# A change to a kernel

A Trainium2 kernel in Tile. Each change is traced through the code before it is run; then its result is given, and at the end why.

## The inputs

From the reference program:

~~~python
kernel_name = 'mk_macaron_d4_jaxref_r8_82cc13'
~~~

The reference program's inputs, by name, type and shape:

~~~text
L0_attn_x: float32 [2, 512, 256]
L0_attn_q_w: float32 [256, 256]
L0_attn_k_w: float32 [256, 256]
L0_attn_v_w: float32 [256, 256]
L0_attn_g_w: float32 [256, 256]
L0_attn_out_w: float32 [256, 256]
L0_attn_fc1_w: float32 [256, 1024]
L0_attn_fc1_b: float32 [1024]
L0_attn_fc2_w: float32 [1024, 256]
L0_attn_fc2_b: float32 [256]
L0_attn_retn_norm_w: float32 [256]
L0_attn_final_norm_w: float32 [256]
L0_ffn_wg_router: float32 [32, 256]
L0_ffn_w_gate: float32 [32, 256, 176]
L0_ffn_w_up: float32 [32, 256, 176]
L0_ffn_w_down: float32 [32, 176, 256]
L0_ffn_ws_gate: float32 [256, 352]
L0_ffn_ws_up: float32 [256, 352]
L0_ffn_ws_down: float32 [352, 256]
L1_attn_Wq: float32 [256, 256]
L1_attn_bq: float32 [256]
L1_attn_Wk: float32 [256, 256]
L1_attn_bk: float32 [256]
L1_attn_Wv: float32 [256, 256]
L1_attn_bv: float32 [256]
L1_attn_Wo: float32 [256, 256]
L1_attn_bo: float32 [256]
L1_attn_Wi: float32 [256, 1]
L1_attn_bi: float32 [1]
L1_ffn_weight: float32 [256, 256]
L1_ffn_bias: float32 [256]
L2_attn_W_in: float32 [256, 1288]
L2_attn_conv_w: float32 [768, 4]
L2_attn_conv_b: float32 [768]
L2_attn_dt_bias: float32 [8]
L2_attn_A_log: float32 [8]
L2_attn_D_param: float32 [8]
L2_attn_norm_w: float32 [512]
L2_attn_W_out: float32 [512, 256]
L2_ffn_wg: float32 [256, 8]
L2_ffn_W: float32 [8, 256, 256]
L2_ffn_b: float32 [8, 256]
L3_attn_in_proj_w: float32 [256, 8512]
L3_attn_conv_w: float32 [4352, 4]
L3_attn_conv_b: float32 [4352]
L3_attn_dt_bias: float32 [64]
L3_attn_A_log: float32 [64]
L3_attn_D_param: float32 [64]
L3_attn_norm_w: float32 [4096]
L3_attn_out_proj_w: float32 [4096, 256]
L3_ffn_gate_w: float32 [8, 256]
L3_ffn_w1: float32 [8, 256, 176]
L3_ffn_w2: float32 [8, 176, 256]
L3_ffn_w3: float32 [8, 256, 176]
L3_ffn_sw1: float32 [256, 176]
L3_ffn_sw2: float32 [176, 256]
L3_ffn_sw3: float32 [256, 176]
~~~

## The kernel

This version passes the check below. Parts that the changes do not touch are left out, as marked.

~~~python
from contextlib import ExitStack, contextmanager, nullcontext
from functools import partial
from itertools import groupby
import numpy as np
import concourse.bass as bass
import concourse.tile as tile
from concourse import mybir
F32 = mybir.dt.float32
AF = mybir.ActivationFunctionType
ALU = mybir.AluOpType
AX = mybir.AxisListType
I32 = mybir.dt.int32
PSUM = bass.MemoryType.PSUM
DRAM = bass.MemoryType.DRAM
P = 128
B, S, D = 2, 512, 256
T = B * S
NC = T // P
CB = S // P
KD = D // P
EPS = 1e-5
NH, DH = 16, 16
WCOLS = 3072
_CST = {}
def _const_array():
    p = np.arange(P)[:, None]
    f = np.arange(P)[None, :]
    parts = {
# ... lines 29 to 38 left out
    at, out = 0, []
# ... lines 40 to 45 left out
def _retention_tables():
# ... lines 47 to 52 left out
    norm = np.sqrt(np.cumsum(np.exp(i * decay), 0))
# ... lines 54 to 56 left out
    for base in (cos, sin * sign):
        rows = [(base[:, None, :] * g[:, :, None]).reshape(S, D) for g in (qf, kf)]
# ... lines 59 to 62 left out
class Net:
    def __init__(self, ctx, tc, a, out):
# ... lines 65 to 67 left out
        self.dram = ctx.enter_context(tc.tile_pool(name="hbm", bufs=1, space=DRAM))
        self.turn, self.calls = 0, 0
# ... lines 70 to 89 left out
    def row(self, name, n=D, pool=None):
        t = (pool or self.keep).tile([P, n], F32, name="row_" + name)
        self.nc.gpsimd.dma_start(t, self.a[name].partition_broadcast(P))
        return t
# ... lines 94 to 97 left out
    def evac(self, out, in_):
        self.turn ^= 1
        if self.turn:
# ... lines 101 to 104 left out
    def in_order(self, tail, engines=("PE", "Activation", "DVE", "Pool")):
        traced = self.nc.cur_bb.bb.instructions
        last = traced[-1]
        yield
        start = next(k for k in reversed(range(len(traced))) if traced[k] is last) + 1
        for i in traced[start:]:
            e = i.engine.name
            if e in engines:
                if e in tail:
                    self.tc.add_manual_dep(
                        i,
                        tail[e].name,
                        mybir.DependencyInfo(mybir.DependencyClass.NoSync, mybir.DependencyReason.DATA),
                        reason="in_order",
                    )
                tail[e] = i
    def rsqrt(self, out, in_, scale=1.0):
        self.nc.scalar.activation(out, in_, AF.Sqrt, bias=self.eps, scale=scale)
        self.nc.vector.reciprocal(out, out)
    def settle(self, b):
        if b in self.pending:
            self.pending.pop(b)()
# ... lines 127 to 130 left out
    def transpose_tokens(self, src, dst, psum, half):
        for k in range(KD):
            ps = psum.tile([P, S], F32, tag="mm", name="ps_tr")
            for j in range(CB):
                self.nc.tensor.transpose(
                    ps[:, j * P : (j + 1) * P], src[:, j, k * P : (k + 1) * P], self.ident
                )
            self.evac(dst[:, k, half * S : (half + 1) * S], ps)
    def moments(self, pool, b):
        nc = self.nc
        self.settle(b)
        st = pool.tile([P, CB, 6], F32, name=f"ln_st{b}")
        mv = pool.tile([P, CB, 2], F32, name=f"ln_mv{b}")
        for cc in range(CB):
# ... lines 145 to 147 left out
    def layernorm(self, pool, xn, b):
        nc = self.nc
        mv = self.moments(pool, b)
        rstd = pool.tile([P, CB], F32, name=f"ln_rstd{b}")
        nc.gpsimd.tensor_scalar(rstd, mv[:, :, 1], EPS, None, ALU.add)
        nc.gpsimd.tensor_tensor(rstd, rstd, self.mhalf, ALU.pow)
        for cc in range(CB):
            c = b * CB + cc
            nc.vector.tensor_scalar(
                xn[:, cc, :], self.x[:, c, :], mv[:, cc, 0:1], rstd[:, cc : cc + 1], ALU.subtract, ALU.mult
            )
# ... lines 159 to 169 stand in the diff
        nc.scalar.activation(out, h, AF.Square)
        nc.vector.tensor_reduce(r, out, AX.X, ALU.add)
        self.rsqrt(r, r, scale=1.0 / D)
        for c in range(NC):
            nc.vector.scalar_tensor_tensor(out[:, c, :], h[:, c, :], r[:, c : c + 1], w, ALU.mult, ALU.mult)
# ... lines 175 to 194 left out
    def logits(self, pool, psum, xT, wT, e):
        lg = pool.tile([P, NC, e], F32, name="lg")
        ps = psum.tile([P, NC, e], F32, tag="mm", name="ps_lg")
        for c in range(NC):
            for k in range(KD):
                self.nc.tensor.matmul(
                    ps[:, c, :], xT[:, k, c * P : (c + 1) * P], wT[:, k, :], start=(k == 0), stop=(k == KD - 1)
# ... lines 202 to 204 left out
    def router_weights(self, pool, psum, hbm, e):
        nc = self.nc
        w = pool.tile([e, D], F32, name="router")
        nc.sync.dma_start(w, hbm)
        wT = pool.tile([P, KD, e], F32, name="routerT")
        ps = psum.tile([P, KD, e], F32, tag="mm", name="ps_rt")
        for k in range(KD):
# ... lines 212 to 230 stand in the diff
        acc = [psA.tile([P, 2, D], F32, tag="acc", name=f"acc{i}") for i in range(2)]
        def front(gv, uv, bw):
            pg = psM.tile([P, S], F32, tag="mm", name="pg")
            pu = psM.tile([P, S], F32, tag="mm", name="pu")
            for ps, wv in ((pg, gv), (pu, uv)):
                for k in range(KD):
                    nc.tensor.matmul(ps[:bw], wv[:, k, :], xT[:, k, cols], start=(k == 0), stop=(k == KD - 1))
            s = work.tile([P, S], F32, tag="s", name="s")
            h = work.tile([P, S], F32, tag="h", name="h")
            nc.scalar.activation(s[:bw], pg[:bw], AF.Silu)
            nc.vector.scalar_tensor_tensor(h[:bw], s[:bw], scale, pu[:bw], ALU.mult, ALU.mult)
            return h
        def back(h, dv, bw, first, last):
            for tc_ in range(CB):
                nc.tensor.matmul(
                    acc[tc_ // 2][:, tc_ % 2, :],
                    h[:bw, tc_ * P : (tc_ + 1) * P],
                    dv,
# ... lines 249 to 253 left out
        for n, (gv, uv, dv, bw) in enumerate(blocks):
            h = front(gv, uv, bw)
            if pending is not None:
                back(*pending)
            pending = (h, dv, bw, n == 0, n == len(blocks) - 1)
        back(*pending)
        for i in range(2):
            c0 = half * CB + 2 * i
            nc.vector.tensor_tensor(self.x[:, c0 : c0 + 2, :], self.x[:, c0 : c0 + 2, :], acc[i], ALU.add)
    def comb_transposed(self, pool, psum, comb, groups):
        ct = pool.tile([8, groups, T], F32, name="combT")
        for g in range(groups):
            for half in range(B):
                ps = psum.tile([8, S], F32, tag="mm", name="ps_ct")
# ... lines 268 to 271 left out
                self.evac(ct[:, g, half * S : (half + 1) * S], ps)
        return ct
    def slot_lists(self, sb, tp, psM, mask, e, n, cap, r):
        nc = self.nc
        LO, CT = 32, 32
        HI = n // LO
        ET = CT // HI
        NG = e // (ET * P // CT)
# ... lines 280 to 283 left out
        pos = psM.tile([P, NC + 1, e], F32, tag="mm", name="ps_pos")
# ... lines 285 to 288 left out
        row = tp.tile([P, NC, e], F32, name="sl_row")
        for c in range(NC):
            nc.vector.tensor_tensor_scan(row[:, c, :], self.ones[:, :e], mask[:, c, :], 0.0, ALU.mult, ALU.add)
        nc.vector.tensor_tensor(row, row, first.unsqueeze(2).to_broadcast([P, NC, e]), ALU.add)
        full = sb.tile([P, 1], F32, name="sl_full")
        nc.vector.tensor_reduce(full, pos[:, NC, :], AX.X, ALU.max)
# ... lines 295 to 322 left out
        ps = psM.tile([P, NG, LO, ET], F32, tag="mm", name="ps_sl")
# ... lines 324 to 343 left out
        pt = psM.tile([P, NG, P // 4], F32, tag="mm", name="ps_slt")
# ... lines 345 to 351 left out
        get = sb.tile([P, nt], I32, name="sl_get")
# ... lines 353 to 358 left out
    def experts_sparse(self, ew, ps, xes, table, rows, lists, w, ex, f, tiles, per, ahead=4, wp=None):
        nc = self.nc
        get, put = lists
        FH = f // 2
        g, up, down = w
# ... lines 364 to 438 left out
        st, held = {}, {}
# ... lines 440 to 460 left out
    def moe(self, pre, names, E, F, K, FS, PER, tiles, cap, r, scores, scale):
# ... lines 462 to 465 left out
        with ExitStack() as es:
            lists = es.enter_context(tc.tile_pool(name="f0li", bufs=1))
            table = self.dram.tile([T, RW], F32, name=f"table{self.calls}")
            rows = self.dram.tile([r * T, D], F32, name=f"rows{self.calls}")
# ... lines 470 to 473 left out
            with ExitStack() as fs:
                psA = fs.enter_context(tc.tile_pool(name="f0a", bufs=2, space=PSUM))
                psM = fs.enter_context(tc.tile_pool(name="f0m", bufs=4, space=PSUM))
                psL = fs.enter_context(tc.tile_pool(name="f0l", bufs=2, space=PSUM))
                xT = fs.enter_context(tc.tile_pool(name="xT", bufs=1)).tile([P, KD, T], F32, name="xT")
                work = fs.enter_context(tc.tile_pool(name="f0w", bufs=2))
                sb = fs.enter_context(tc.tile_pool(name="f0", bufs=1))
                with tc.tile_pool(name="ln", bufs=1) as lp:
                    tv = table[:, :D].rearrange("(b c p) d -> b p c d", p=P, b=B)
                    rT = self.router_weights(sb, psM, router, E)
                    tail = {}
                    with self.in_order(tail, ("PE",)):
                        for b in range(B):
                            xn = lp.tile([P, CB, D], F32, name=f"xn{b}")
# ... lines 488 to 499 left out
                get, put, full = self.slot_lists(lists, sb, psL, mask, E, PER * P, cap, r)
# ... lines 501 to 514 left out
            with tc.tile_pool(name="f0p", bufs=1, space=PSUM) as psE:
# ... lines 516 to 519 left out
            with tc.tile_pool(name="f0q", bufs=1, space=PSUM) as psE:
                some = nc.values_load(over[0:1, 0:1], min_val=0, max_val=1)
                wp = es.enter_context(tc.tile_pool(name="f0o", bufs=3))
                with tc.If(some > 0):
                    rest = list(range(len(tiles), -(-cap // P)))
                    self.experts_sparse(ew, psE, xes, *args, rest, PER, ahead=0, wp=wp)
        def add_rows(b):
            for c0 in range(b * CB, (b + 1) * CB, 2):
# ... lines 528 to 530 left out
                for i in range(2):
                    y, xc, n = y2[:, i], self.x[:, c0 + i, :], K
# ... lines 533 to 539 left out
    def l0_ffn(self):
        nc = self.nc
        E, K = 32, 6
# ... lines 543 to 562 left out
    def l0_weights(self):
        with self.tc.tile_pool(name="l0keep", bufs=1) as sb:
# ... lines 565 to 575 left out
    def l0_attn(self):
        nc, tc, a = self.nc, self.tc, self.a
        pre = "L0_attn_"
        HQ = 32
        NQ = P // HQ
        NG = NH // NQ
        assert NQ == NG
        with ExitStack() as es:
            sb = es.enter_context(tc.tile_pool(name="a0", bufs=1))
            wk = es.enter_context(tc.tile_pool(name="a0w", bufs=2))
            psS = es.enter_context(tc.tile_pool(name="a0s", bufs=1, space=PSUM))
            psM = es.enter_context(tc.tile_pool(name="a0m", bufs=3, space=PSUM))
# ... lines 588 to 598 left out
            def scales(b):
                bs = slice(b * CB, (b + 1) * CB)
# ... lines 601 to 608 left out
            for i in range(2):
                ts.append(sb.tile([P, 2, NH, HQ], F32, name=f"t{i}"))
                nc.gpsimd.memset(ts[i], 0.0)
            for i in range(4):
                vas.append(sb.tile([P, NH, HQ], F32, name=f"va{i}"))
                nc.gpsimd.memset(vas[i], 0.0)
                nc.gpsimd.memset(vas[i][:, :, DH : DH + 1], 1.0)
            for i in range(3):
                kvs.append(sb.tile([P, NG, P], F32, name=f"kv{i}"))
                nc.gpsimd.memset(kvs[i], 0.0)
            S_ = [dict() for _ in range(NC)]
            def norm(c):
                hn = wk.tile([P, D], F32, tag="hn", name="hn")
                nc.vector.tensor_scalar(
                    hn, self.x[:, c, :], mvs[c // CB][:, c % CB, 0:1], rr[:, c : c + 1], ALU.subtract, ALU.mult
                )
                nc.scalar.activation(
                    h0[:, c, :], self.x[:, c, :], AF.Identity, bias=nb[:, c : c + 1], scale=rstd[:, c : c + 1]
                )
                pt = psM.tile([P, KD, P], F32, tag="mm", name="pt_h")
                for k in range(KD):
                    nc.tensor.transpose(pt[:, k, :], hn[:, k * P : (k + 1) * P], self.ident)
                hT = wk.tile([P, KD, P], F32, tag="hT", name="hT")
                for k in range(KD):
                    nc.scalar.mul(hT[:, k, :], pt[:, k, :], nw[:, k : k + 1])
                S_[c]["hT"] = hT
            def project(c):
                cc, hT = c % CB, S_[c].pop("hT")
                pq = psM.tile([P, 2 * D], F32, tag="mm", name="pq")
                for k in range(KD):
                    nc.tensor.matmul(pq, hT[:, k, :], w1[:, k, 0:2, :], start=(k == 0), stop=(k == KD - 1))
                pv = psM.tile([P, 2, D], F32, tag="mm", name="pv")
# ... lines 641 to 664 left out
            def turn(c):
                cc, t, va = c % CB, S_[c].pop("t"), S_[c]["va"]
                for n, name in ((1, "kT"), (0, "qT")):
                    pt = psM.tile([P, NG, P], F32, tag="mm", name="pt_" + name)
                    for g in range(NG):
                        nc.tensor.transpose(
                            pt[:, g, :], t[:, n, g * NQ : (g + 1) * NQ, :].rearrange("p h d -> p (h d)"), self.ident
                        )
                    S_[c][name] = wk.tile([P, NG, P], F32, tag=name, name=name)
                    nc.scalar.copy(S_[c][name], pt)
                if cc < CB - 1:
                    kv, old = kvs[c % 3], kvs[(c - 1) % 3]
                    pk = psM.tile([P, NG, P], F32, tag="mm", name="pkv")
                    for g in range(NG):
                        nc.tensor.matmul(
                            pk[:, g, :],
                            t[:, 1, g * NQ : (g + 1) * NQ, :].rearrange("p h d -> p (h d)"),
                            va[:, g * NQ : (g + 1) * NQ, :],
                            start=True,
                            stop=True,
                        )
                    for r in range(NQ):
                        q = slice(r * HQ, (r + 1) * HQ)
                        if cc == 0:
                            nc.vector.tensor_copy(kv[q, :, q], pk[q, :, q])
                        else:
                            nc.vector.tensor_tensor(kv[q, :, q], pk[q, :, q], old[q, :, q], ALU.add)
# ... lines 692 to 735 left out
                pt = psM.tile([P, NG, P], F32, tag="mm", name="pt_o")
# ... lines 737 to 760 left out
                pt = psM.tile([P, KD, P], F32, tag="mm", name="pt_d")
# ... lines 762 to 766 left out
            def out(c):
                odT = S_[c].pop("odT")
                pw = psM.tile([P, D], F32, tag="mm", name="pw")
                for k in range(KD):
                    nc.tensor.matmul(pw, odT[:, k, :], w1[:, k, 4, :], start=(k == 0), stop=(k == KD - 1))
                xc, hc = self.x[:, c, :], h0[:, c, :]
# ... lines 773 to 778 left out
            def mlp_in(b):
                bs = slice(b * CB, (b + 1) * CB)
# ... lines 781 to 788 left out
                    pt = psM.tile([P, CB, P], F32, tag="mm", name="pt_m")
# ... lines 790 to 792 left out
            def mlp_up(b, fs):
                if b not in gTs:
                    gTs[b] = wk.tile([P, NF, S], F32, tag="gT", name="gT", bufs=1)
                for f in fs:
                    pf = psS.tile([P, S], F32, tag=f"s{f % 4}", name="pf")
                    for k in range(KD):
                        nc.tensor.matmul(
                            pf, w2[:, k, f * P : (f + 1) * P], mT[b][:, k, :], start=(k == 0), stop=(k == KD - 1)
                        )
                    nc.scalar.activation(gTs[b][:, f, :], pf, AF.Gelu_apprx_tanh, bias=fb1[:, f : f + 1])
# ... lines 803 to 805 left out
                    py = psS.tile([P, D], F32, tag=f"s{cc % 4}", name="py")
# ... lines 807 to 812 left out
            norm(0)
# ... lines 814 to 818 left out
            for s in range(NC + 4):
                if 0 <= s - 2 < NC:
                    scores(s - 2)
                if s + 1 < NC:
                    norm(s + 1)
# ... lines 824 to 834 left out
                if 0 <= s - 1 < NC:
                    turn(s - 1)
# ... lines 837 to 844 left out
    def l1_ffn_ahead(self):
        nc, tc = self.nc, self.tc
        self.bwT = self.keep.tile([P, KD, D], F32, name="bwT")
        self.hb = self.row("L1_ffn_bias")
        with tc.tile_pool(name="f1p", bufs=1) as sb, tc.tile_pool(name="f1pm", bufs=2, space=PSUM) as psM:
# ... lines 850 to 854 left out
            bw = sb.tile([P, KD, D], F32, name="bw")
            nc.vector.tensor_scalar(bw, w, 0.0, 2.0, ALU.is_ge, ALU.mult)
            for c in range(KD):
                nc.vector.tensor_scalar(bw[:, c, :], bw[:, c, :], -1.0, al[:, c : c + 1], ALU.add, ALU.mult)
            nc.vector.tensor_tensor(bw, bw, w, ALU.subtract)
            nc.vector.tensor_tensor(bw, bw, w, ALU.add)
            for k in range(KD):
                ps = psM.tile([P, D], F32, tag="mm", name="ps_bw")
                for c in range(KD):
                    nc.tensor.transpose(ps[:, c * P : (c + 1) * P], bw[:, c, k * P : (k + 1) * P], self.ident)
                nc.vector.tensor_scalar(self.bwT[:, k, :], ps, 0.5, None, ALU.mult)
            nc.vector.tensor_scalar(self.hb, self.hb, 0.5, None, ALU.mult)
    def l1_ffn(self):
# ... lines 868 to 874 stand in the diff
                nc.vector.tensor_tensor(xb, xb, self.hb.unsqueeze(1).to_broadcast([P, CB, D]), ALU.add)
                for c in range(b * CB, (b + 1) * CB):
                    ps = psM.tile([P, D], F32, tag="mm", name="ps_y")
                    for k in range(KD):
                        nc.tensor.matmul(
                            ps, xT[:, k, c * P : (c + 1) * P], self.bwT[:, k, :], start=(k == 0), stop=(k == KD - 1)
                        )
                    nc.vector.tensor_tensor(self.x[:, c, :], self.x[:, c, :], ps, ALU.add)
    def l1_attn(self):
# ... lines 884 to 889 left out
        with ExitStack() as es:
            psS = es.enter_context(tc.tile_pool(name="a1s", bufs=1, space=PSUM))
            psM = es.enter_context(tc.tile_pool(name="a1m", bufs=2, space=PSUM))
            sb = es.enter_context(tc.tile_pool(name="a1", bufs=1))
            wt = self.w("w4")[:, : KD * 4 * D].rearrange("p (k n d) -> p k n d", k=KD, n=4)
            for n, name in enumerate(("Wq", "Wk", "Wv", "Wo")):
# ... lines 896 to 899 left out
            bv, bo, bi = self.row(pre + "bv"), self.row(pre + "bo"), self.row(pre + "bi", 1)
            before = sb.tile([P, CB, S], F32, name="before")
# ... lines 902 to 905 left out
            xn = sb.tile([P, NC, D], F32, name="xn")
            xT = sb.tile([P, KD, T], F32, name="xT")
            for b in range(B):
                xr = xn[:, b * CB : (b + 1) * CB, :]
                self.layernorm(sb, xr, b)
                self.transpose_tokens(xr, xT, psM, b)
                xb = self.x[:, b * CB : (b + 1) * CB, :]
                nc.vector.tensor_tensor(xb, xb, bo.unsqueeze(1).to_broadcast([P, CB, D]), ALU.add)
            pi = psM.tile([P, NC], F32, tag="mm", name="pi")
            for c in range(NC):
                for k in range(KD):
                    nc.tensor.matmul(
                        pi[:, c : c + 1],
                        xT[:, k, c * P : (c + 1) * P],
# ... lines 920 to 931 left out
            for b in range(B):
                bs = slice(b * CB, (b + 1) * CB)
                pb = psM.tile([P, S], F32, tag="mm", name="pb")
# ... lines 935 to 964 left out
                    pq = psM.tile([P, S], F32, tag="mm", name="pq")
# ... lines 966 to 978 left out
                px = psM.tile([P, KD + 1, P], F32, tag="mm", name="px")
# ... lines 980 to 999 left out
                pk = psM.tile([P, KD, P], F32, tag="mm", name="pk")
# ... lines 1001 to 1020 left out
                pv = psM.tile([P, D], F32, tag="mm", name="pv")
# ... lines 1022 to 1032 left out
            NQ = NH // Q
# ... lines 1034 to 1050 left out
            def turn(n):
                p = st[n]
                pt = psS.tile([P, Q, P], F32, name=f"ps_t{n % 2}")
                for h in range(Q):
                    nc.tensor.transpose(pt[:, h, :], p[:, h, :], self.ident)
                pT = sb.tile([P, Q, P], F32, name=f"pT{n % 2}")
                nc.scalar.copy(pT, pt)
                st[n] = pT
            def values(n):
# ... lines 1060 to 1062 left out
                pT = st.pop(n)
# ... lines 1064 to 1067 left out
                if q == NQ - 1:
                    finish(c, po.pop(c))
            def finish(c, pc):
                em = sb.tile([P, NH], F32, tag="em", name="em", bufs=2)
                nc.scalar.activation(em, mx[:, c, :], AF.Exp, scale=-1.0)
# ... lines 1073 to 1079 left out
            def project(c):
                of = outs.pop(c)
                pt = psM.tile([P, KD, P], F32, tag="mm", name="pt2")
# ... lines 1083 to 1086 left out
                pw = psM.tile([P, D], F32, tag="mm", name="pw")
# ... lines 1088 to 1092 left out
            for n in range(N + 5):
# ... lines 1094 to 1097 left out
                if 0 <= n - 2 < N:
                    turn(n - 2)
# ... lines 1100 to 1102 left out
    def l2_weights(self):
        nc, tc, a = self.nc, self.tc, self.a
        E = 8
        pre = "L2_ffn_"
        self.mixer_constants("L2_attn_", 8)
        with tc.tile_pool(name="f2keep", bufs=1) as keep:
# ... lines 1109 to 1113 left out
            with tc.tile_pool(name="f2pm", bufs=4, space=PSUM) as psM:
# ... lines 1115 to 1120 left out
                            ps = psM.tile([P, 2, KD, P], F32, tag="mm", name="ps_w8")
# ... lines 1122 to 1128 left out
                                ps.rearrange("p e c d -> p (e c d)"),
                            )
            yield
    def l2_ffn(self):
        nc, tc = self.nc, self.tc
# ... lines 1134 to 1140 stand in the diff
            lg = self.logits(sb, psM, xT, self.wg8, E)
            m = sb.tile([P, NC], F32, name="m")
            oh = sb.tile([P, NC, E], F32, name="oh")
            bc = m.unsqueeze(2).to_broadcast([P, NC, E])
            nc.vector.tensor_reduce(m, lg, AX.X, ALU.max)
            nc.vector.tensor_tensor(oh, lg, bc, ALU.is_equal)
            nc.vector.tensor_tensor(lg, lg, bc, ALU.subtract)
            nc.scalar.activation(lg, lg, AF.Exp)
# ... lines 1149 to 1156 left out
            for c in range(NC):
                cs = slice(c * P, (c + 1) * P)
                xc = self.x[:, c, :]
                pb = psM.tile([P, D], F32, tag="mm", name="pb")
                nc.tensor.matmul(pb, combT[:, 0, cs], self.b8, start=True, stop=True)
                nc.vector.tensor_tensor(xc, xc, pb, ALU.add)
                for e2 in range(E // 2):
                    ps = psM.tile([P, 2, D], F32, tag="mm", name="ps_y")
                    for k in range(KD):
                        nc.tensor.matmul(
                            ps, xT[:, k, cs], self.w8T[:, k, 2 * e2 : 2 * e2 + 2, :], start=(k == 0), stop=(k == KD - 1)
                        )
                    for e in range(2):
                        ei = 2 * e2 + e
                        nc.vector.scalar_tensor_tensor(
                            xc, ps[:, e, :], lg[:, c, ei : ei + 1], xc, ALU.mult, ALU.add
                        )
    def mixer_constants(self, pre, nh):
        nc, tc, a = self.nc, self.tc, self.a
        NX = nh * 64 // P
        R = NX + 2
        prm = self.keep.tile([P, 2, nh], F32, name=pre + "prm")
        for n, name in enumerate(("dt_bias", "A_log")):
            nc.sync.dma_start(prm[:, n, :], a[pre + name].partition_broadcast(P))
        cols = self.keep.tile([P, 7, R], F32, name=pre + "cols")
        with tc.tile_pool(name=pre + "c", bufs=1) as sb, tc.tile_pool(name=pre + "cp", bufs=1, space=PSUM) as ps:
            cw = sb.tile([R, P, 4], F32, name="cwr")
            nc.sync.dma_start(cw, a[pre + "conv_w"].rearrange("(m p) w -> m p w", p=P))
            v = sb.tile([R, 3, P], F32, name="vr")
            nc.vector.memset(v, 0.0)
            nc.sync.dma_start(v[:, 0, :], a[pre + "conv_b"].rearrange("(m p) -> m p", p=P))
            nc.sync.dma_start(v[:NX, 1, :], a[pre + "norm_w"].rearrange("(m p) -> m p", p=P))
            d = sb.tile([NX, 2], F32, name="dr")
            nc.sync.dma_start(d, a[pre + "D_param"].rearrange("(m two) -> m two", two=2))
            nc.vector.tensor_copy(
                v[:NX, 2, :].rearrange("m (two d) -> m two d", two=2), d.unsqueeze(2).to_broadcast([NX, 2, P // 2])
            )
            pt = ps.tile([P, 7, R], F32, name="pt_c")
            for w in range(4):
                nc.tensor.transpose(pt[:, w, :], cw[:, :, w], self.ident[:R, :R])
# ... lines 1197 to 1200 left out
    wb = None
    def mamba_ahead(self, pre, win, nh):
        NB = 2 * P + nh
        self.wb = self.w("wb")[:, : KD * NB].rearrange("p (k f) -> p k f", k=KD)
        self.nc.sync.dma_start(self.wb, self.a[pre + win][:, 2 * nh * 64 :].rearrange("(k p) f -> p k f", p=P))
    def mamba(self, pre, win, wout, nh):
        nc, tc, a = self.nc, self.tc, self.a
        HP, HG = 64, 8
        DI = nh * HP
        NG = nh // HG
        GC = HG * HP
# ... lines 1212 to 1221 stand in the diff
            if self.wb is None:
                self.mamba_ahead(pre, wname, nh)
            wb, self.wb = self.wb, None
            cw, cb, nw, dcol, prm = self.mix
            cw = cw.rearrange("p w m -> p m w")
            top = psA.tile([P, P], F32, name="top")
            nc.vector.memset(top, TOP)
            M = psA.tile([P, CB, P], F32, name="M")
            dt = sb.tile([P, NC, nh], F32, name="dt")
            dA = sb.tile([P, NC, nh], F32, name="dA")
            dec = sb.tile([P, NC, nh], F32, name="dec")
            cd = sb.tile([P, NC, nh], F32, name="cd")
            jb = sb.tile([P, NC, nh], F32, name="jb")
            nA = sb.tile([P, nh], F32, name="nA")
            rows = dram.tile([2, NG, NC, HG * P], F32, name="rows")
            wk = es.enter_context(tc.tile_pool(name=pre + "w", bufs=2))
            def decay_sums(b):
                bs = slice(b * CB, (b + 1) * CB)
                d, da = dt[:, bs, :], dA[:, bs, :]
                sh = [P, CB, nh]
                t1 = wk.tile(sh, F32, tag="dt1", name="dt1", bufs=1)
                t2 = wk.tile(sh, F32, tag="dt2", name="dt2", bufs=1)
                pd = psM.tile(sh, F32, tag="mm", name="pd")
                for cc in range(CB):
                    c = b * CB + cc
                    for k in range(KD):
                        nc.tensor.matmul(
                            pd[:, cc, :], xT[:, k, c * P : (c + 1) * P], wb[:, k, 2 * P :], start=(k == 0), stop=(k == KD - 1)
                        )
                nc.vector.tensor_tensor(t1, pd, prm[:, 0, :].unsqueeze(1).to_broadcast(sh), ALU.add)
                nc.vector.scalar_tensor_tensor(t2, t1, -1.0, t1, ALU.mult, ALU.min)
                if b == 0:
# ... lines 1254 to 1261 stand in the diff
                nc.vector.scalar_tensor_tensor(
                    da, d, -1.0, nA.unsqueeze(1).to_broadcast(sh), ALU.mult, ALU.mult
                )
                nc.vector.tensor_scalar(t1, d, 1e-18, None, ALU.max)
                nc.scalar.activation(jb[:, bs, :], t1, AF.Ln)
                cr = wk.tile([nh, 2, S], F32, tag="cr", name="cr", bufs=1)
                ps = psM.tile([nh, S], F32, tag="mm", name="ps_row")
                for cc in range(CB):
                    nc.tensor.matmul(
                        ps[:, cc * P : (cc + 1) * P],
                        dA[:, b * CB + cc, :],
                        self.c["le"][:, :P],
# ... lines 1274 to 1281 stand in the diff
                            rows[i, g, bs].rearrange("c (h t) -> h c t", t=P),
                            cr[g * HG : (g + 1) * HG, i, :].rearrange("h (c t) -> h c t", t=P),
                        )
# ... lines 1285 to 1290 stand in the diff
                    nc.scalar.activation(out[:, bs, :], ps, AF.Exp)
                nc.vector.tensor_tensor(dec[:, bs, :], dec[:, bs, :], d, ALU.mult)
            def conv(wv, m, b, out):
                pp = psM.tile([P, S], F32, tag="mm", name="pp")
                for k in range(KD):
# ... lines 1296 to 1316 stand in the diff
                for cc in range(CB):
                    cs = slice(b * S + cc * P, b * S + (cc + 1) * P)
                    bt = BTs[b][:, cc * P : (cc + 1) * P]
                    nc.tensor.transpose(pb[:, cc, :], bt, self.ident)
                    nc.tensor.matmul(pm[:, cc, :], bt, CT[:, cs], start=True, stop=True)
                nc.scalar.copy(Bt[:, b * CB : (b + 1) * CB, :], pb)
                m = wk.tile([P, CB, P], F32, tag="xd", name="Msb")
                nc.vector.tensor_tensor(
                    m, pm, self.c["le"][:, :P].unsqueeze(1).to_broadcast([P, CB, P]), ALU.mult
                )
                nc.scalar.copy(M, m)
            def bp(t):
                return t.unsqueeze(2).to_broadcast([P, HG, HP])
            wxs = {}
            def fetch_wx(b, g):
                wxs[b, g] = wk.tile([P, KD, GC], F32, tag="wx", name="wx")
                nc.sync.dma_start(
                    wxs[b, g], win[:, DI + g * GC : DI + (g + 1) * GC].rearrange("(k p) f -> p k f", p=P)
                )
            def new_unit(b, g):
# ... lines 1337 to 1339 left out
                u["wx"] = wxs.pop((b, g))
                u["wo"] = wt[:, KD * GC : KD * GC + NM * D].rearrange("p (c d) -> p c d", d=D)
                gc = slice(g * GC, (g + 1) * GC)
                nc.sync.dma_start(u["wz"], win[:, gc].rearrange("(k p) f -> p k f", p=P))
                nc.sync.dma_start(u["wo"], wout[gc, :].rearrange("(c p) d -> p c d", p=P))
                u["xt"] = self.w("xt")[:, : CB * GC].rearrange("p (c f) -> p c f", c=CB)
                u["xc"] = wk.tile([P, NM, S], F32, tag="xc", name="xc")
                u["state"] = wk.tile([P, HG, HP], F32, tag="state", name="state")
# ... lines 1348 to 1358 stand in the diff
                    nc.tensor.transpose(pt[:, cc, :], u["xc"][:, m, cc * P : (cc + 1) * P], self.ident)
                nc.scalar.copy(u["xt"][:, :, m * P : (m + 1) * P], pt)
                n = u["g"] * NM + m
                nc.scalar.mul(u["xc"][:, m, :], u["xc"][:, m, :], dcol[:, n : n + 1])
            def fetch(u, cc):
                c = u["b"] * CB + cc
                k = {"u": u, "cc": cc, "c": c, "hs": slice(u["g"] * HG, (u["g"] + 1) * HG)}
                if cc % 2 == 0:
                    lms[u["b"], u["g"]] = wk.tile([P, 2, HG, P], F32, tag="lm", name="lm")
                k["lm2"] = lms[u["b"], u["g"]]
                k["lm"] = k["lm2"][:, cc % 2]
                nc.sync.dma_start(k["lm"].rearrange("p h t -> p (h t)"), rows[0, u["g"], c].partition_broadcast(P))
                if cc > 0:
                    k["ce"] = wk.tile([P, HG, P], F32, tag="ce", name="ce", bufs=3)
                    nc.sync.dma_start(
                        k["ce"].rearrange("p h t -> p (h t)"), rows[1, u["g"], c].partition_broadcast(P)
                    )
                return k
            def exponents(k):
                for h in range(HG):
                    n = k["u"]["g"] * HG + h
                    nc.vector.scalar_tensor_tensor(
                        k["lm"][:, h, :], k["lm"][:, h, :], jb[:, k["c"], n : n + 1], top, ALU.add, ALU.min
                    )
            def raised(k):
                nc.scalar.activation(k["lm2"], k["lm2"], AF.Exp)
            def masked(k):
                nc.vector.tensor_tensor(
                    k["lm"], k["lm"], M[:, k["cc"], :].unsqueeze(1).to_broadcast([P, HG, P]), ALU.mult
                )
            def from_start(k):
                if k["cc"] > 0:
                    ct = CT[:, k["c"] * P : (k["c"] + 1) * P].unsqueeze(1).to_broadcast([P, HG, P])
                    nc.gpsimd.tensor_tensor(k["ce"], k["ce"], ct, ALU.mult)
            def z_gate(k):
                u, c = k["u"], k["c"]
                pz = psM.tile([P, NM, P], F32, tag="mm", name="pz")
                for m in range(NM):
                    for kk in range(KD):
                        nc.tensor.matmul(
                            pz[:, m, :],
                            u["wz"][:, kk, m * P : (m + 1) * P],
                            xT[:, kk, c * P : (c + 1) * P],
# ... lines 1402 to 1404 left out
                k["sg"] = wk.tile([P, NM, P], F32, tag="sg", name="sg")
                nc.scalar.activation(k["sg"], pz, AF.Silu)
            def to_end(k):
                u, c = k["u"], k["c"]
                if k["cc"] < CB - 1:
                    k["xd"] = wk.tile([P, HG, HP], F32, tag="xd", name="xd")
                    x3 = u["xt"][:, k["cc"], :].rearrange("p (h d) -> p h d", h=HG)
                    nc.gpsimd.tensor_tensor(k["xd"], x3, bp(dec[:, c, k["hs"]]), ALU.mult)
            def main(k):
                u, cc, c, state = k["u"], k["cc"], k["c"], k["u"]["state"]
                py = k["py"] = psA.tile([P, NM, P], F32, name="py")
                for m in range(NM):
                    srcs = [(u["xt"][:, cc, :], k["lm"])]
                    if cc > 0:
                        srcs.append((state.rearrange("p h d -> p (h d)"), k["ce"]))
                    for n, (w, v) in enumerate(srcs):
# ... lines 1421 to 1432 left out
            def new_state(k):
                cc, c, state = k["cc"], k["c"], k["u"]["state"]
                if cc < CB - 1:
                    pst = psM.tile([P, HG, HP], F32, tag="mm", name="pst")
# ... lines 1437 to 1442 left out
            def gate(k):
                u, cc, py = k["u"], k["cc"], k["py"]
                y = k["y"] = wk.tile([P, NM, P], F32, tag="y", name="y")
                nc.vector.tensor_tensor(y, u["xc"][:, :, cc * P : (cc + 1) * P], py, ALU.add)
                nc.gpsimd.tensor_tensor(y, y, k["sg"], ALU.mult)
            def squares(k):
# ... lines 1449 to 1452 left out
                else:
                    sq = wk.tile([P, GC], F32, tag="sq", name="sq")
# ... lines 1455 to 1457 left out
            def project(k):
                u, cc = k["u"], k["cc"]
                for m in range(NM):
                    nc.tensor.matmul(
# ... lines 1462 to 1465 left out
                        stop=(u["g"] == NG - 1 and m == NM - 1),
                        skip_group_check=True,
                    )
            def add_row(b):
                pr = psM.tile([P, CB], F32, tag="mm", name="pr")
                for cc in range(CB):
                    for m in range(NM):
                        nc.tensor.matmul(
# ... lines 1474 to 1477 left out
                            stop=(m == NM - 1),
                        )
                rs = wk.tile([P, CB], F32, tag="rs", name="rs")
                self.rsqrt(rs, pr, scale=1.0 / DI)
                for cc in range(CB):
                    xc = self.x[:, b * CB + cc, :]
                    nc.vector.scalar_tensor_tensor(
                        xc, yacc[cc // 2][:, cc % 2, :], rs[:, cc : cc + 1], xc, ALU.mult, ALU.add
                    )
            assert NM == CB
            us = {}
            order = [(b, g) for b in range(B) for g in range(NG)]
            steps = [(n, cc) for n in range(len(order)) for cc in range(CB)]
            NS = len(steps)
            def unit(n):
                if n not in us:
                    us[n] = new_unit(*order[n])
                return us[n]
            ks, lms = {}, {}
# ... lines 1497 to 1523 stand in the diff
                last = order[n] == (0, NG - 1)
                k, ahead = ks[s], s + 2 < NS
                with self.in_order(tail):
                    if s > 0:
                        squares(ks[s - 1])
                    if cc == 0 and n + 2 < len(order):
                        fetch_wx(*order[n + 2])
                    chunk(s + 3)
                    if cc % 2 and ahead:
# ... lines 1533 to 1539 stand in the diff
                    z_gate(k)
                    to_end(k)
                    if rest:
                        rest()
                        back = (us[n + 1], cc)
                    if cc % 2 and ahead:
                        raised(ks[s + 1])
                    elif cc % 2 == 0:
                        masked(ks[s + 1])
                    if s + 1 < NS:
                        from_start(ks[s + 1])
                    main(k)
                    gate(k)
                    if cc % 2 == 0 and ahead:
                        exponents(ks[s + 2])
                    if s > 0:
                        project(ks.pop(s - 1))
                if s > 0 and n and cc == 0 and order[n][1] == 0:
                    add_row(order[n - 1][0])
# ... lines 1559 to 1569 stand in the diff
    def l2_attn(self):
        self.mamba("L2_attn_", "W_in", "W_out", 8)
    def l3_attn_ahead(self):
        self.mamba_ahead("L3_attn_", "in_proj_w", 64)
    def l3_attn(self):
        self.mamba("L3_attn_", "in_proj_w", "out_proj_w", 64)
    def store(self):
        for b in range(B):
            self.settle(b)
# ... lines 1579 to 1586 left out
def macaron_kernel(tc, a, out, stages=STAGES):
    with ExitStack() as ctx:
        net = Net(ctx, tc, a, out)
        at = 0
# ... lines 1591 to 1593 left out
        for layer, parts in groupby(stages, lambda s: s[:2]):
            with getattr(net, layer + "_weights", nullcontext)():
                for s in parts:
                    at += 1
                    net.ahead = getattr(net, stages[at] + "_ahead", None) if at < len(stages) else None
# ... lines 1599 to 1618 left out
~~~

## The check

Each version is built for the chip and then run in the instruction-level simulator with its race detector on. The run must end, and the outputs must be finite and agree with the reference within bounds. A version can fail by a data race, a semaphore race, a deadlock, NaN or inf, wrong values, a read of memory that it has not written, or a refusal by the build. The simulator fills memory that was never written with NaN and refuses most reads of bytes that still belong to an earlier tile. Tile gives a tile its slot at its first write; tiles of one tag take their slots in the order in which the code first writes them, while other ready work may be reordered; a deadlock over slots is found when the kernel is built.

## Change 1, to the kernel above

~~~diff
--- before.py
+++ after.py
@@ -159,11 +159,16 @@
     def layernorm_T(self, es, psum):
         xT = es.enter_context(self.tc.tile_pool(name="xT", bufs=1)).tile([P, KD, T], F32, name="xT")
         p = es.enter_context(self.tc.tile_pool(name="ln", bufs=1))
+        xns = {}
+        def norm(b):
+            xns[b] = p.tile([P, CB, D], F32, tag="xn", name="xn")
+            self.layernorm(p, xns[b], b)
+        def turn(b):
+            self.transpose_tokens(xns.pop(b), xT, psum, b)
         def row(b):
-            xn = p.tile([P, CB, D], F32, tag="xn", name="xn")
-            self.layernorm(p, xn, b)
-            self.transpose_tokens(xn, xT, psum, b)
-        return xT, row
+            norm(b)
+            turn(b)
+        return xT, row, norm, turn
     def rms(self, pool, out, h, w):
         nc = self.nc
         r = pool.tile([P, NC], F32, tag="rms", name="rms")
@@ -212,19 +217,22 @@
             nc.tensor.transpose(ps[:, k, :], w[:, k * P : (k + 1) * P], self.ident[:e, :e])
         nc.vector.tensor_copy(wT, ps)
         return wT
-    def load_shared(self, g, up, down, f, bw=88):
+    def load_shared(self, g, up, down, f):
         nc = self.nc
+        n = -(-f // P)
+        bw = P if n > 2 else f // n
         w = self.w("wsh")
         gv = w[:, : KD * f].rearrange("p (k f) -> p k f", k=KD)
         uv = w[:, KD * f : 2 * KD * f].rearrange("p (k f) -> p k f", k=KD)
-        dv = w[:bw, 2 * KD * f : 2 * KD * f + f // bw * D].rearrange("p (c d) -> p c d", d=D)
+        dv = w[:, 2 * KD * f : 2 * KD * f + n * D].rearrange("p (c d) -> p c d", d=D)
         nc.sync.dma_start(gv, g.rearrange("(k p) f -> p k f", p=P))
         nc.sync.dma_start(uv, up.rearrange("(k p) f -> p k f", p=P))
-        nc.sync.dma_start(dv, down.rearrange("(c p) d -> p c d", p=bw))
-        return [
-            (gv[:, :, i * bw : (i + 1) * bw], uv[:, :, i * bw : (i + 1) * bw], dv[:, i, :], bw)
-            for i in range(f // bw)
-        ]
+        full = f // bw
+        nc.sync.dma_start(dv[:bw, :full], down[: full * bw].rearrange("(c p) d -> p c d", p=bw))
+        if full < n:
+            nc.sync.dma_start(dv[: f - full * bw, full], down[full * bw :])
+        at = [(i * bw, min((i + 1) * bw, f)) for i in range(n)]
+        return [(gv[:, :, a:b], uv[:, :, a:b], dv[: b - a, i, :], b - a) for i, (a, b) in enumerate(at)]
     def shared_unit(self, work, psA, psM, xT, blocks, half, scale):
         nc = self.nc
         cols = slice(half * S, (half + 1) * S)
@@ -868,7 +876,7 @@
         nc, tc = self.nc, self.tc
         with ExitStack() as es:
             psM = es.enter_context(tc.tile_pool(name="f1m", bufs=8, space=PSUM))
-            xT, row = self.layernorm_T(es, psM)
+            xT, row, norm, turn = self.layernorm_T(es, psM)
             for b in range(B):
                 row(b)
                 xb = self.x[:, b * CB : (b + 1) * CB, :]
@@ -1134,7 +1142,7 @@
         E = 8
         with ExitStack() as es:
             psM = es.enter_context(tc.tile_pool(name="f2m", bufs=8, space=PSUM))
-            xT, row = self.layernorm_T(es, psM)
+            xT, row, norm, turn = self.layernorm_T(es, psM)
             for b in range(B):
                 row(b)
             sb = es.enter_context(tc.tile_pool(name="f2", bufs=1))
@@ -1212,10 +1220,11 @@
         NM = GC // P
         NX = DI // P
         TOP = 85.0
+        few = NG == 1
         wname, win, wout = win, a[pre + win], a[pre + wout]
         with ExitStack() as es:
             psM = es.enter_context(tc.tile_pool(name=pre + "m", bufs=3, space=PSUM))
-            xT, row = self.layernorm_T(es, psM)
+            xT, row, norm, turn = self.layernorm_T(es, psM)
             sb = es.enter_context(tc.tile_pool(name=pre + "s", bufs=1))
             dram = es.enter_context(tc.tile_pool(name=pre + "h", bufs=1, space=DRAM))
             psA = es.enter_context(tc.tile_pool(name=pre + "a", bufs=1, space=PSUM))
@@ -1254,8 +1263,10 @@
                     nc.scalar.activation(nA, prm[:, 1, :], AF.Exp)
                 nc.vector.tensor_scalar(d, t1, 0.0, None, ALU.max)
                 nc.scalar.activation(t1, t2, AF.Exp)
+                yield
                 nc.vector.tensor_scalar(t2, t1, 1.0, None, ALU.add)
                 nc.scalar.activation(da, t2, AF.Ln)
+                yield
                 nc.vector.scalar_tensor_tensor(t2, t2, -1.0, t1, ALU.add, ALU.subtract)
                 nc.vector.tensor_tensor(d, d, t2, ALU.subtract)
                 nc.vector.tensor_tensor(d, d, da, ALU.add)
@@ -1274,8 +1285,9 @@
                         start=True,
                         stop=True,
                     )
+                yield
+                nc.scalar.activation(cr[:, 1, :], ps, AF.Exp)
                 nc.vector.tensor_copy(cr[:, 0, :], ps)
-                nc.scalar.activation(cr[:, 1, :], ps, AF.Exp)
                 for g in range(NG):
                     for i in range(2):
                         nc.sync.dma_start(
@@ -1285,6 +1297,7 @@
                 ps = psM.tile(sh, F32, tag="mm", name="ps_cum")
                 nc.tensor.matmul(ps, self.c["le"][:, :P], da, start=True, stop=True)
                 nc.vector.tensor_tensor(jb[:, bs, :], jb[:, bs, :], ps, ALU.subtract)
+                yield
                 for out, lhsT in ((dec, self.c["gt"]), (cd, self.ones)):
                     ps = psM.tile(sh, F32, tag="mm", name="ps_dec")
                     nc.tensor.matmul(ps, lhsT, da, start=True, stop=True)
@@ -1296,21 +1309,22 @@
                     nc.tensor.matmul(
                         pp, wv[:, k, :], xT[:, k, b * S : (b + 1) * S], start=(k == 0), stop=(k == KD - 1)
                     )
-                acc = wk.tile([P, S], F32, tag="cacc", name="cacc")
+                acc = wk.tile([P, S], F32, tag="cacc", name="cacc", bufs=2 if few else 3)
                 nc.scalar.mul(acc, pp, cw[:, m, 3:4])
-                for w in range(2, -1, -1):
-                    nc.vector.scalar_tensor_tensor(
-                        acc[:, 3 - w :], pp[:, : S - 3 + w], cw[:, m, w : w + 1], acc[:, 3 - w :], ALU.mult, ALU.add
-                    )
-                return lambda: nc.scalar.activation(out, acc, AF.Silu, bias=cb[:, m : m + 1])
+                def taps():
+                    for w in range(2, -1, -1):
+                        nc.vector.scalar_tensor_tensor(
+                            acc[:, 3 - w :], pp[:, : S - 3 + w], cw[:, m, w : w + 1], acc[:, 3 - w :], ALU.mult, ALU.add
+                        )
+                return taps, lambda: nc.scalar.activation(out, acc, AF.Silu, bias=cb[:, m : m + 1])
             CT = sb.tile([P, T], F32, name="CT")
             Bt = sb.tile([P, NC, P], F32, name="Bt")
             BTs = {}
             def conv_b(b):
                 BTs[b] = wk.tile([P, S], F32, tag="BT", name="BT", bufs=1)
-                conv(wb[:, :, 0:P], NX, b, BTs[b])()
+                return conv(wb[:, :, 0:P], NX, b, BTs[b])
             def conv_c(b):
-                conv(wb[:, :, P : 2 * P], NX + 1, b, CT[:, b * S : (b + 1) * S])()
+                return conv(wb[:, :, P : 2 * P], NX + 1, b, CT[:, b * S : (b + 1) * S])
             def products(b):
                 pb = psM.tile([P, CB, P], F32, tag="mm", name="pb")
                 pm = psM.tile([P, CB, P], F32, tag="mm", name="pm")
@@ -1348,11 +1362,11 @@
                 return u
             def prep_front(u, m):
                 wo, g = u["wo"], u["g"]
-                silu = conv(u["wx"][:, :, m * P : (m + 1) * P], g * NM + m, u["b"], u["xc"][:, m, :])
+                taps, silu = conv(u["wx"][:, :, m * P : (m + 1) * P], g * NM + m, u["b"], u["xc"][:, m, :])
                 def rest():
                     nc.scalar.mul(wo[:, m, :], wo[:, m, :], nw[:, g * NM + m : g * NM + m + 1])
                     silu()
-                return rest
+                return taps, rest
             def prep_back(u, m):
                 pt = psM.tile([P, CB, P], F32, tag="mm", name="pt")
                 for cc in range(CB):
@@ -1497,27 +1511,70 @@
             def chunk(s):
                 if s < NS and s not in ks:
                     ks[s] = fetch(unit(steps[s][0]), steps[s][1])
-            row(0)
-            decay_sums(0)
-            conv_b(0)
-            conv_c(0)
-            for i in range(min(2, len(order))):
-                fetch_wx(*order[i])
-            unit(0)
-            for i in range(3):
-                chunk(i)
-            products(0)
-            for m in range(NM):
-                prep_front(us[0], m)()
-                if m:
-                    prep_back(us[0], m - 1)
-            for i in (0, 1):
-                exponents(ks[i])
-            raised(ks[0])
-            back = (us[0], NM - 1)
-            row(1)
-            decay_sums(1)
+            def both(parts):
+                for p in parts:
+                    p()
+            later = {}
             tail = {}
+            with self.in_order(tail, ("PE", "Activation", "DVE")):
+                row(0)
+                for i in range(min(2, len(order))):
+                    fetch_wx(*order[i])
+                d0, d1 = decay_sums(0), decay_sums(1)
+                next(d0)
+                if few:
+                    row(1)
+                bt, bs_ = conv_b(0)
+                bt()
+                next(d0)
+                ct, cs_ = conv_c(0)
+                self.settle(1)
+                ct()
+                next(d0)
+                if few:
+                    bs_()
+                    cs_()
+                unit(0)
+                pf = [prep_front(us[0], 0)]
+                pf[0][0]()
+                next(d0)
+                next(d0, None)
+                if few:
+                    next(d1)
+                    next(d1)
+                    next(d1)
+                else:
+                    bs_()
+                    cs_()
+                for i in range(3):
+                    chunk(i)
+                pf.append(prep_front(us[0], 1))
+                products(0)
+                pf[1][0]()
+                pf[0][1]()
+                pf[1][1]()
+                prep_back(us[0], 0)
+                pf.append(prep_front(us[0], 2))
+                pf[2][0]()
+                pf[2][1]()
+                prep_back(us[0], 1)
+                if few:
+                    next(d1)
+                    next(d1, None)
+                exponents(ks[0])
+                exponents(ks[1])
+                pf.append(prep_front(us[0], 3))
+                pf[3][0]()
+                pf[3][1]()
+                raised(ks[0])
+                prep_back(us[0], 2)
+                back = (us[0], NM - 1)
+                if not few:
+                    later[0] = [lambda: norm(1)]
+                    later[1] = [lambda: turn(1), lambda: next(d1)]
+                    later[2] = [lambda: next(d1), lambda: next(d1)]
+                    later[3] = [lambda: next(d1)]
+                    later[4] = [lambda: next(d1, None)]
             for s in range(NS):
                 n, cc = steps[s]
                 nxt = n + 1 < len(order)
@@ -1533,7 +1590,10 @@
                         exponents(ks[s + 2])
                     elif cc % 2 == 0:
                         masked(k)
-                    rest = prep_front(unit(n + 1), cc) if nxt else None
+                    rest = None
+                    if nxt:
+                        taps, rest = prep_front(unit(n + 1), cc)
+                        taps()
                     if back:
                         prep_back(*back)
                         back = None
@@ -1559,11 +1619,12 @@
                 with self.in_order(tail):
                     new_state(k)
                     if last and cc == 0:
-                        conv_b(1)
+                        both(conv_b(1))
                     elif last and cc == 1:
-                        conv_c(1)
+                        both(conv_c(1))
                     elif last and cc == CB - 1:
                         products(1)
+                    both(later.get(s, ()))
             squares(ks[NS - 1])
             project(ks.pop(NS - 1))
             add_row(B - 1)
~~~

### Trace

1. Hunks in order.
- `layernorm_T`: splits `row` into `norm` and `turn` over dict `xns`; tag "xn", bufs=1, now possibly held between the two. Returns four names.
- `load_shared`: block width becomes `P` or `f // n`; touches `gv`, `uv`, `dv` slices of `wsh` and the down DMA.
- `l1_ffn`, `l2_ffn`: unpack four names.
- `mamba`: adds `few = NG == 1`.
- `decay_sums`: becomes a generator with four `yield`s; live across them are `t1`, `t2`, `cr` (bufs=1) and PSUM tile `ps_row` (tag "mm"). The ACT and DVE reads of `ps_row` swap order.
- `conv`: returns `taps` and the Silu lambda; "cacc" gets 2 or 3 buffers; `pp` (tag "mm") stays live until `taps()`.
- `conv_b`, `conv_c`, `prep_front`: return pairs.
- Prologue: re-sequenced inside `in_order(tail, ("PE", "Activation", "DVE"))`, with `later` for the wide case.
- Main loop: `taps()` directly after `prep_front`; `both(...)` at the tail.

2. `layernorm_T`. Does every caller match the new return? Three callers are printed (`l1_ffn`, `l2_ffn`, `mamba`) and each unpacks four. In the wide case `norm(1)` is issued at step 0 and `turn(1)` at step 1. `xns[1]` reuses the slot of `xns[0]`, which `turn(0)` popped and read inside `row(0)`. That order is consistent.

3. `load_shared`. With `n = ceil(f/128)`, take f = 176 as a trial: n = 2, bw = 88, full = 2, and the tail branch is skipped; dv[:88, :2] is fully written and blocks are (0,88), (88,176). Take f = 352: n = 3, bw = 128, full = 2, and the tail DMA writes dv[:96, 2] from rows 256 to 351; the last block reads `dv[:96, 2]`. Written bytes cover read bytes in both. A case with n = 2 and odd f would drop a row, but f's value stands in left-out lines, so nothing rests on that. The DMA sides split rows by `(c p)` on the DRAM side only, and partition stays dim 0 in SBUF.

4. Generator counts. The yields stand after `activation(t1, t2, AF.Exp)` (1), after `activation(da, t2, AF.Ln)` (2), before the `cr` Exp (3), and after the `jb` subtract (4). Five advances finish it.
- d0: `next` after `row(0)`, after `bt()`, after `ct()`, after `pf[0][0]()`, then `next(d0, None)`: five.
- d1, few: three together, then `next(d1)` and `next(d1, None)`: five.
- d1, wide: `later[1]` one, `later[2]` two, `later[3]` one, `later[4]` one: five.
Both halves complete, so no consumer misses its data for want of an advance.

5. bufs=1 tags in `decay_sums`. Does d1's `t1` collide with d0's? In the few case d0 is finished by `next(d0, None)` before the first `next(d1)`. In the wide case d1 begins in the main loop. "dt1", "dt2" and "cr" are therefore released in trace order before their second use.

6. "cacc". Few, 2 slots: accumulators for B and C are live until `bs_()` and `cs_()`, which both precede `prep_front(us[0], 0)`; then pf0 and pf1 use the two; both Silus come before `prep_front(us[0], 2)`. Wide, 3 slots: B, C, pf0; then `bs_()`, `cs_()`, then pf1. The maximum is met exactly in each case.

7. PSUM tag "mm" in `mamba`. The pool is `psM = ... name=pre + "m", bufs=3, space=PSUM`, so three banks serve all "mm" tiles. `l2_attn` calls `self.mamba("L2_attn_", "W_in", "W_out", 8)`: nh = 8, HG = 8, NG = 1, so `few` is true. Live tiles for that call:
- `row(0)`: two `ps_tr`, evacuated. `next(d0)`: `pd`, read by the `t1` add. `row(1)`: again two, evacuated.
- `conv_b(0)`: `pp`, finished by `bt()`. `conv_c(0)`: `pp`, finished by `ct()`.
- third `next(d0)`: `ps_row`(0) written, held. `prep_front(us[0], 0)`: `pp`0, finished by `pf[0][0]()`. Fourth `next(d0)` reads `ps_row`(0) through `cr`, then takes `ps_cum`; `next(d0, None)` takes two `ps_dec`; each is read at once. All clear.
- three `next(d1)`: `pd` taken and read; then `ps_row`(1) is written by four matmuls and the generator stops at the third yield. Its readers, `activation(cr[:, 1, :], ps, AF.Exp)` and `tensor_copy(cr[:, 0, :], ps)`, lie after that yield. One slot held.
- `pf.append(prep_front(us[0], 1))`: `pp`1 is written and read by `nc.scalar.mul(acc, pp, ...)`; its three tap reads wait for `pf[1][0]()`. Two slots held.
- `products(0)`: allocates `pb` and `pm`. Three, then four.

8. Can a slot come free for `pm` before its first write? The loop writes `nc.tensor.transpose(pb[:, cc, :], ...)` and then `nc.tensor.matmul(pm[:, cc, :], ...)`, so for cc = 0 `pb` takes the third slot and `pm` asks for a fourth. Candidates:
- `ps_row`(1): freed by the next `next(d1)`, traced after `prep_back(us[0], 1)`. The ACT Exp and the DVE copy there follow the `Bt` copy and the `m` multiply of `products(0)` in their engines' chains.
- `pp`1: freed by `pf[1][0]()`, traced after `products(0)`. The DVE op `nc.vector.tensor_tensor(m, pm, ...)` precedes those taps, and `in_order` adds an edge from each DVE instruction to the one before. The taps wait for `m`, and `m` waits for `pm`.
- `pb`: freed by `nc.scalar.copy(Bt[...], pb)`, which needs transposes cc = 1, 2, 3. The PE chain puts transpose cc = 1 after matmul `pm` cc = 0, which waits for the slot.
All three releases depend on `pm`'s first write. The cycle is closed under any schedule, since `in_order` binds PE, Activation and DVE alike.

9. Is the chain really active here? The block is `with self.in_order(tail, ("PE", "Activation", "DVE"))` with an empty `tail`, and after the body `add_manual_dep(i, tail[e].name, ...)` is called for every later instruction of those engines. The decorator is in left-out lines, but the passing code already uses it with `with`. Each tile is at most one bank: `ps_row` is [8, 512] fp32 = 2048 bytes and `pp`, `pb`, `pm` are 2048 bytes each. The Trainium skill's PSUM page gives 2 KiB per bank, and no two live tiles share a slot.

10. The wide call (nh = 64, NG = 8) at the same place: `ps_row`(0) has been read, d1 has not started, so `pp`1, `pb`, `pm` are three tiles in three slots. That call fits; only the few call overfills.

11. Remaining places. The main loop takes `taps()` straight after `prep_front`, so `pp` is released early. `both(conv_b(1))` runs taps, then Silu, as before. In the wide case `later[2]` runs yields 2 and 3 and `later[3]` the reads, so one `ps_row` is held through step 3, alongside `pp`, `pt` and `pz`, which are consumed by ops traced near their writes. No second fault is established there.

12. Weighing. The other hunks close on printed lines. The one certain fault is the fourth live "mm" tile in the prologue of the nh = 8 call: `ps_row`(1), `pp`1, `pb`, `pm` against `bufs=3`, with every release ordered behind `pm`. Slot deadlocks are met at build, before any value is computed. The forecast is a deadlock over PSUM slots.

Verdict before the run: it deadlocks (chance of passing: 4 in 100).

### Result

The version deadlocked.

~~~text
DeadlockException: Deadlock detected!
Tile pm_9702 (needed by I-9704, InstMatmult from kernel.py::1335) is waiting for a slot of tag 'mm' of pool 'L2_attn_m' (bufs=3); all of that tag's slots are held by pb_9701, pp_9696, ps_row_9682.
If the tiles on a line above must be live at the same time, raise bufs= for their tag or give some of them another tag.
  line 1677, in kernel: nc, arrays = build(inputs)
  line 1672, in build: with tile.TileContext(nc) as tc:
~~~

## Trying a fix

Steps 7 and 8 found it: pm_9702 needs a fourth 'mm' slot of L2_attn_m (bufs=3), while pb_9701, pp_9696 and ps_row_9682 hold all three. Calling pf[1][0]() first frees pp and keeps the split of decay_sums.

~~~diff
--- before.py
+++ after.py
@@ -1550,6 +1550,6 @@
                     chunk(i)
                 pf.append(prep_front(us[0], 1))
+                pf[1][0]()
                 products(0)
-                pf[1][0]()
                 pf[0][1]()
                 pf[1][1]()
~~~

The taps need only pp and its accumulator, so pp is released without waiting for products(0); ps_row, pb and pm then fill exactly three slots. Later tiles of the prologue find pb or pm read by the Bt copy and the m multiply. In the wide call ps_row is already free there. No space is added. The remaining risk is a second fault behind this deadlock, in the wide call's deferred steps or in left-out lines. Chance of passing: 86 in 100.

The patched version passed the check.

The patched version passed, so the forecast held; it was not run on a chip. The patch cures the fault: with `pf[1][0]()` called first, the release of `pp` no longer stands behind `pm`. It gives up only the room in which `products(0)` ran between `prep_front(us[0], 1)` and its taps. By the same count on the printed lines, putting `products(0)` ahead of that `prep_front` would serve too, but it was not run. The wide call's deferred steps passed along with the rest, but no run tested them alone.

## Why change 1 failed

The rule that decides the case is that a tile's slot must have a release that is not ordered behind the tile waiting for it. The three slots come from `bufs=3`, and the order from the `add_manual_dep` edges of `in_order`. Before the change the readers of `ps_row` and the taps directly followed their producers, and the prologue stood outside `in_order`.

On a chip. The build stops while the instructions are being ordered, so no program exists and nothing reaches a chip.

The trace in hindsight. The forecast before the run was right. Step 7 decided it with the count of four "mm" tiles, and step 8 closed the cycle by following all three releases.

One remark in step 1 is false: `cr` is listed among the tiles "live across" the yields, but it is written and read only between the third and fourth yield.

The result settles step 9's doubt about the decorator of `in_order`, which stands in left-out lines: the chain was active. Step 3 tried values of f while the calls that pass f stand in left-out lines, and nothing rested on them. Step 11 found no second fault in the wide case, where `ps_row` is held through step 3; the patched version keeps that part as it was and passed.

To carry over. When the readers of a tile are deferred, by a generator or by a returned function, inside a block that fixes engine order, count for each branch the tiles of the tag whose last read is still to come, together with those of the code run in between, against the tag's slots. Where they exceed the slots, check whether every release is ordered behind the tile that waits.
